# A change to a kernel

A Trainium2 kernel in Tile for eight cores. Each change is traced through the code before it is run; then its result is given, and at the end why.

## The inputs

From the reference program:

~~~python
kernel_name = 'mk_seq_preln_d1_jaxref_r8_27af44'
~~~

The reference program's inputs, by name, type and shape, before any split over the cores:

~~~text
L0_attn_x: bfloat16 [8, 256, 128]
L0_attn_W_xproj: bfloat16 [96, 128]
L0_attn_W_dt: bfloat16 [128, 64]
L0_attn_b_dt: bfloat16 [128]
L0_attn_A_log: bfloat16 [128, 16]
L0_attn_D: bfloat16 [128]
L0_ffn_router_weight: bfloat16 [8, 128]
L0_ffn_ff_pre_act_weight: bfloat16 [8, 512, 128]
L0_ffn_gate_weight: bfloat16 [8, 512, 128]
L0_ffn_ff_post_act_weight: bfloat16 [8, 128, 512]
~~~

## The kernel

This version passes the check below.

~~~python
import math
from contextlib import ExitStack
import ml_dtypes
import numpy as np
import concourse.bass as bass
from concourse import mybir
from concourse.kernels.custom_comms.mesh import tile_mesh_allgather_device
BF = mybir.dt.bfloat16
F32 = mybir.dt.float32
U32 = mybir.dt.uint32
ACT = mybir.ActivationFunctionType
ALU = mybir.AluOpType
AX = mybir.AxisListType
E = mybir.EngineType
GROUPS = [list(range(8))]
CAP, EPS = 640, 1.1920929e-07
DIAG = (False, False)
BANKS = {"ra": 2, "rb": 2, "po": 2}
ORDER = """
selx2:V selx0:P bn_0:V selx3:P selx1:S ag_0:V ~11 Td:PE lnv_0:S ~1 Tw:PE exv_0:S wdtTc:S xn_0:V wBC:S ~1 wc:PE bn_1:V
expA:S Tx_0:PE ag_1:V selA2:P wcc:V lnv_1:S bdf:V xT_0:V selA1:V exv_1:S ~3 bc_0:PE z_0:PE selA0:P xn_1:V wT0:PE
bcc_0:S zm_0:V Tx_1:PE mine0:V za_0:S wT1:PE xT_1:S zx:V pe01:PE ze_0:S snd0:P mine1:V z_1:PE wT2:PE zl_0:S zm_1:V
pw01:PE dgD:P ux:V mine2:S pd01:PE dl_0:V snd1:P px01:PE dx_0:V za_1:S xi0:PE snd2:P Tr:PE ex01:S px02:PE bt01:V
selA3:P ze_1:S ~1 pd02:PE rwT:V cp02:S sc01:V pd00:PE px03:PE zl_1:S bt02:P ex02:S px00:PE cp03:S dl_1:V ~1 pd03:PE
hc01:V cy1:S cp00:S dx_1:P bc_1:PE bt03:V y01:PE sc02:V ex03:S ~1 px12:PE bt00:P bcc_1:S cp12:S ~3 px13:PE sc03:V
cy2:S hc02:P ex00:S px11:PE cp13:S ~1 pd12:PE sc00:V pd11:PE cp11:S hc03:P y02:PE px10:PE ex12:S cp10:S bt12:V ~3
pd10:PE bt13:P hc00:V y03:PE cy0:S ex11:S sc12:V ~2 y00:PE ex10:S pd13:PE bt10:P x2c0:S ex13:S bs0:V hc12:V cy3:S
tbl:S ag0:V sc13:V r00:P r10:P bt11:P h20:V sc10:V ~20 Th0:PE xi1:PE y12:PE hT0:S hc13:P ~1 g06:PE lm0:PE g01:PE
sc11:V si06:S p00:PE p05:PE si01:S hc10:P g03:PE y13:PE pc05:S lg0:V g04:PE hc11:V pc00:S mx0:V ~1 y11:PE dd0:V
y10:PE mi0:V th0:S eq0:V si03:S bs1:V p04:PE tm0:P p01:PE ag1:V tr0:V si04:S r01:P g07:PE te0:V m01:V r11:P pc04:S
g00:PE zs0:V si07:S es0:V h21:V p07:PE m04:P db0:V p06:PE ua0:V si00:S rc0:V ub0:V g05:PE m07:V Th1:PE pc06:S o01:PE
kw0:P g02:PE hT1:V si05:S c01:V p02:PE m06:P m00:V lm1:PE p12:PE si02:S g14:PE m05:V o00:PE pc12:S lg1:V m02:V g16:PE
si14:S o06:PE mx1:V p16:PE si16:S c06:V dd1:P p13:PE mi1:V g11:PE th1:S eq1:V c00:S m16:V tm1:P g13:PE pc13:S cn:PE
o02:PE tr1:V cnc:S a00:PE si11:S p03:PE te1:V csd:P c02:V es1:P o05:PE ua1:P zs1:V si13:S m03:V p11:PE o04:PE x2c1:S
g12:PE m13:P pc11:S db1:V c05:V p10:PE rc1:V ub1:V si12:S c04:V o16:PE kw1:V p14:PE pc10:S c16:V o03:PE m11:P m12:V
g10:PE c03:S o13:PE m14:V si10:S g15:PE o12:PE c13:V si15:S p15:PE m10:V o14:PE c12:V g17:PE m15:V c14:S a03:PE
o11:PE si17:S o10:PE c11:V a14:PE p17:PE fin0:V c10:S o15:PE m17:V o07:PE c15:S a10:PE c07:V a15:PE o17:PE fin1:V
send0:P c17:V cs:V send1:P cm:V cf:V
"""
def input_shard_spec():
    s = ("core_a", "core_b", "hbm")
    return {
        "L0_attn_x": (s, None, None),
        "L0_ffn_ff_pre_act_weight": (s, None, None),
        "L0_ffn_gate_weight": (s, None, None),
        "L0_ffn_ff_post_act_weight": (s, None, None),
    }
def kernel(tc, ins, outs):
    nc = tc.nc
    bf = lambda a: np.ascontiguousarray(np.asarray(a).astype(ml_dtypes.bfloat16))
    p = np.arange(128)
    sely_d = nc.inline_tensor(bf((p // 16)[:, None] == np.arange(8)[None, :]), "c_sely")
    toks_d = nc.inline_tensor(np.arange(2048, dtype=np.float32), "c_toks")
    x, out = ins["L0_attn_x"], outs[0]
    V, S, P, T = nc.vector, nc.scalar, nc.gpsimd, nc.tensor
    with ExitStack() as st:
        cst = st.enter_context(tc.sbuf_pool(name="cst", bufs=1))
        wk = st.enter_context(tc.sbuf_pool(name="wk", bufs=3))
        ps = st.enter_context(tc.psum_pool(name="ps", bufs=1))
        sb = lambda shape, dt, name: cst.tile(shape, dt, name=name)
        bank = lambda tag, shape=(128, 512), dt=F32, bufs=2: ps.tile(list(shape), dt, tag=tag, name=tag, bufs=bufs)
        x_sb = sb([128, 2, 128], BF, "x_sb")
        ident = sb([128, 128], BF, "ident")
        sely = sb([128, 8], BF, "sely")
        sel = sb([128, 2048], BF, "sel")
        wx = sb([96, 128], BF, "wx")
        wdt = sb([128, 64], BF, "wdt")
        alog = sb([128, 16], BF, "alog")
        bdt = sb([128, 1], BF, "bdt")
        dcol = sb([128, 1], BF, "dcol")
        rw = sb([8, 128], BF, "rw")
        wraw = [sb([128, 4, 128], BF, f"wraw{q}") for q in range(3)]
        mine = [sb([128, 512], BF, f"mine{q}") for q in range(3)]
        wall = [sb([128, 8, 512], BF, f"wall{q}") for q in range(3)]
        outb = [sb([128, 128], BF, f"outb{j}") for j in range(2)]
        oall = [sb([32, 8, 4, 128], BF, f"oall{j}") for j in range(2)]
        SP = nc.sync
        xv = x[0].rearrange("(j p) d -> j p d", p=128)
        SP.dma_start(x_sb[:, 0, :], xv[0])
        S.dma_start(wdt[:], ins["L0_attn_W_dt"][:, :])
        S.preload_act_table_set("natural_log_exp_and_others")
        SP.dma_start(wx[:], ins["L0_attn_W_xproj"][:, :])
        S.dma_start(x_sb[:, 1, :], xv[1])
        SP.dma_start(alog[:], ins["L0_attn_A_log"][:, :])
        S.dma_start(bdt[:], ins["L0_attn_b_dt"][:].rearrange("(p o) -> p o", o=1))
        w1, wg, w2 = (ins["L0_ffn_ff_pre_act_weight"], ins["L0_ffn_gate_weight"], ins["L0_ffn_ff_post_act_weight"])
        SP.dma_start(wraw[0][:], wg[0].rearrange("(c p) h -> p c h", p=128))
        SP.dma_start(wraw[1][:], w1[0].rearrange("(c p) h -> p c h", p=128))
        SP.dma_start(wraw[2][:].rearrange("p a b -> p (a b)"), w2[0])
        SP.dma_start(sely[:], sely_d[:, :])
        SP.dma_start(dcol[:], ins["L0_attn_D"][:].rearrange("(p o) -> p o", o=1))
        SP.dma_start(rw[:], ins["L0_ffn_router_weight"][:, :])
        mytok = sb([128, 2], F32, "mytok")
        SP.dma_start(mytok[:], toks_d[bass.ds(SP.partition_id() * 256, 256)].rearrange("(j p) -> p j", p=128))
        ones = sb([128, 1], BF, "ones")
        cnt = sb([1, 32], F32, "cnt")
        pick = sb([128, 2, 2, 8], BF, "pick")
        call = sb([1, 8, 32], F32, "call")
        csum = sb([1, 8], F32, "csum")
        cmax = sb([1, 1], F32, "cmax")
        over = sb([1, 1], mybir.dt.int32, "over")
        cs = st.enter_context(ExitStack())
        cc = cs.enter_context(tc.collective(replica_groups=GROUPS, shared_outs=[t[:] for t in wall + oall + [call]], sems=4))
        cs.enter_context(tc.manual_schedule(engines={E.DVE, E.Activation, E.Pool, E.PE, E.SP}))
        P.memset(ones[:], 1.0)
        junk = sb([128, 256], BF, "junk")
        V.memset(junk[:], 0.0)
        idf = sb([128, 128], F32, "idf")
        P.iota(idf[:], [[1, 128]], base=0, channel_multiplier=-1, allow_small_or_imprecise_dtypes=True)
        iot = sb([128, 8], F32, "iot")
        P.iota(iot[:], [[1, 8]], base=0, channel_multiplier=0, allow_small_or_imprecise_dtypes=True)
        epst = sb([128, 1], F32, "epst")
        V.memset(epst[:], 1e-5)
        mhalf = sb([128, 1], F32, "mhalf")
        V.memset(mhalf[:], -0.5)
        dA = [[sb([128, 4, 128 + 2 * j], F32, f"dA{j}_{u}") for u in range(4)] for j in range(2)]
        bt = [[sb([128, 4, 128 + 2 * j], BF, f"bt{j}_{u}") for u in range(4)] for j in range(2)]
        for u in range(4):
            V.memset(dA[0][u][:, :, 0:1], 0.0)
            V.memset(dA[1][u][:, :, 0:2], 0.0)
            V.memset(bt[1][u][:, :, 0:1], 0.0)
        V.tensor_scalar(ident[:], idf[:], 0.0, None, ALU.is_equal)
        xln = sb([128, 2, 128], BF, "xln")
        xlnT = sb([128, 256], BF, "xlnT")
        xs = [xlnT[:, 0:128], xlnT[:, 128:256]]
        rstd = [sb([128, 1], F32, f"rstd{j}") for j in range(2)]
        mv = [sb([128, 2], F32, f"mv{j}") for j in range(2)]
        wdtT = sb([64, 128], BF, "wdtT")
        wBC = sb([128, 2, 8, 16], BF, "wBC")
        wcomb = sb([128, 128], BF, "wcomb")
        expA = sb([128, 16], BF, "expA")
        bdf = sb([128, 1], F32, "bdf")
        selA = [sb([128, 32, 16], BF, f"selA{u}") for u in range(4)]
        delta = [sb([128, 128], BF, f"delta{j}") for j in range(2)]
        dx = [sb([128, 128], BF, f"dx{j}") for j in range(2)]
        bc8 = [sb([128, 2, 128], BF, f"bc8{j}") for j in range(2)]
        zc = [sb([128, 128], F32, f"zc{j}") for j in range(2)]
        zr = [sb([128, 128], (BF, F32)[j], f"zr{j}") for j in range(2)]
        zu = [sb([128, 128], BF, "zu0"), zc[1]]
        zx, ux = sb([128, 128], BF, "zx"), sb([128, 128], BF, "ux")
        rwT = sb([128, 8], BF, "rwT")
        diagD = sb([128, 128], BF, "diagD")
        dxr = [[sb([128, 4, 128], BF, f"dxr{j}_{u}") for u in range(4)] for j in range(2)]
        py = [bank(f"py{j}", bufs=1) for j in range(2)]
        fl = lambda t: t[:].rearrange("p a b -> p (a b)")
        v4 = lambda t: t[:].rearrange("p (a b) -> p a b", a=4)
        hs = [[sb([128, 4, 128 + 2 * j], BF, f"h{j}_{u}") for u in range(4)] for j in range(2)]
        hcs = [[sb([128, 4, 128], BF, f"hc{j}_{u}") for u in range(4)] for j in range(2)]
        x2 = [sb([128, 128], F32, f"x2{j}") for j in range(2)]
        h2 = [sb([128, 128], BF, f"h2{j}") for j in range(2)]
        h2T = [sb([128, 128], BF, f"h2T{j}") for j in range(2)]
        kw8 = [sb([128, 8], F32, f"kw8{j}") for j in range(2)]
        acc = [sb([128, 128], F32, f"acc{j}") for j in range(2)]
        diag = [sb([128, 1024], BF, f"diag{j}") if DIAG[j] else None for j in range(2)]
        h2k = [sb([128, 1024], BF, f"h2k{j}") if DIAG[j] else None for j in range(2)]
        bcast = lambda j, k: bc8[j][:, k, :].unsqueeze(1).broadcast_to([128, 4, 128])
        small = (("b1", 6), ("bst", 6), ("mv", 2), ("rs", 1), ("lg", 8), ("m8", 8), ("dl", 8), ("th", 8), ("tb", 8), ("ex", 8),
                 ("nm", 1), ("nm1", 1), ("zs", 1), ("es", 1), ("den", 1), ("t1", 8))
        L = [{n: sb([128, k], F32, f"{n}{j}") for n, k in small} for j in range(2)]
        for j in range(2):
            L[j]["tp"] = sb([128, 2, 8], F32, f"tp{j}")
        ix = [sb([128, 8], U32, f"ix{j}") for j in range(2)]
        eng = {"V": V, "S": S, "P": P}
        cpy = lambda e, o, i: S.copy(o, i) if e == "S" else eng[e].tensor_copy(o, i)
        pt = {}
        ops = {}
        op = lambda name, fn, alloc=None: ops.__setitem__(name, (fn, alloc))
        wide = ((128, 1024), BF)
        op("Td", lambda b: T.transpose(b[:64, :128], wdt[:], ident[:]), ("ra", *wide))
        op("Tw", lambda b: T.transpose(b[:, :96], wx[:], ident[:96, :96]), ("rb", *wide))
        op("wdtTc", lambda e: cpy(e, wdtT[:], pt["Td"][:64, :128]))
        op("wc", lambda b: T.matmul(b[:, :128], wx[0:64, :], wdtT[:], start=True, stop=True), ("po",))
        op("wcc", lambda e: cpy(e, wcomb[:], pt["wc"][:, :128]))
        op("wBC", lambda e: cpy(e, wBC[:], pt["Tw"][:, 64:96].rearrange("p (k n) -> p k n", k=2).unsqueeze(2).broadcast_to([128, 2, 8, 16])))
        op("expA", lambda e: S.activation(expA[:], alog[:], ACT.Exp))
        op("bdf", lambda e: cpy(e, bdf[:], bdt[:]))
        for u in range(4):
            op(f"selx{u}", lambda e, u=u: cpy(e, sel[:, u * 512 : (u + 1) * 512].rearrange("p (a b) -> p a b", b=16),
                                              ident[:, u * 32 : (u + 1) * 32].unsqueeze(2).broadcast_to([128, 32, 16])))
        op("dgD", lambda e: eng[e].tensor_tensor(diagD[:], ident[:], dcol[:].broadcast_to([128, 128]), ALU.mult))
        for u in range(4):
            op(f"selA{u}", lambda e, u=u: eng[e].tensor_tensor(
                selA[u][:], ident[:, u * 32 : (u + 1) * 32].unsqueeze(2).broadcast_to([128, 32, 16]),
                expA[:].unsqueeze(1).broadcast_to([128, 32, 16]), ALU.mult))
        def front(j):
            d = L[j]
            op(f"bn_{j}", lambda e: V.bn_stats(d["b1"][:], x_sb[:, j, :]))
            op(f"ag_{j}", lambda e: V.bn_aggr(mv[j][:], d["b1"][:]))
            op(f"lnv_{j}", lambda e: S.activation(rstd[j][:], mv[j][:, 1:2], ACT.Ln, bias=epst[:]))
            op(f"exv_{j}", lambda e: S.activation(rstd[j][:], rstd[j][:], ACT.Exp, scale=-0.5))
            op(f"xm_{j}", lambda e: eng[e].tensor_scalar(d["nm1"][:], mv[j][:, 0:1], -1.0, rstd[j][:], ALU.mult, ALU.mult))
            op(f"xn_{j}", lambda e: S.activation(xln[:, j, :], x_sb[:, j, :], ACT.Identity, bias=d["nm1"][:], scale=rstd[j][:]) if e == "S" else V.tensor_scalar(xln[:, j, :], x_sb[:, j, :], mv[j][:, 0:1], rstd[j][:], ALU.subtract, ALU.mult))
            op(f"Tx_{j}", lambda b: T.transpose(b[:, :128], xln[:, j, :], ident[:]), ("rb", *wide))
            op(f"xT_{j}", lambda e: cpy(e, xs[j], pt[f"Tx_{j}"][:, :128]))
            op(f"z_{j}", lambda b: T.matmul(b[:, :128], wcomb[:], xs[j], start=True, stop=True), ("po",))
            op(f"za_{j}", lambda e: S.activation(zc[j][:], pt[f"z_{j}"][:, :128], ACT.Abs, bias=bdf[:]))
            op(f"zm_{j}", lambda e: S.activation(zr[j][:], pt[f"z_{j}"][:, :128], ACT.Relu, bias=bdf[:]) if e == "S" else
               V.tensor_scalar(zr[j][:], pt[f"z_{j}"][:, :128], bdf[:], 0.0, ALU.add, ALU.max))
            op(f"ze_{j}", lambda e: S.activation(zc[j][:], zc[j][:], ACT.Exp, scale=-1.0))
            op(f"zl_{j}", lambda e: S.activation(zu[j][:], zc[j][:], ACT.Ln, bias=1.0))
            op(f"dl_{j}", lambda e: eng[e].tensor_tensor(delta[j][:], zr[j][:], zu[j][:], ALU.add))
            op(f"dx_{j}", lambda e: eng[e].tensor_tensor(dx[j][:], delta[j][:], xs[j], ALU.mult))
            def bcmm(b):
                for k in range(2):
                    T.matmul(b[:, k * 128 : (k + 1) * 128], wBC[:, k].rearrange("p a b -> p (a b)"), xs[j], start=True, stop=True)
            op(f"bc_{j}", bcmm, ("rb",))
            op(f"bcc_{j}", lambda e: cpy(e, fl(bc8[j]), pt[f"bc_{j}"][:, :256]))
            def res():
                T.matmul(py[j][:, :128], ident[:], x_sb[:, j, :], start=True, stop=False)
                T.matmul(py[j][:, :128], xs[j], diagD[:], start=False, stop=False)
            op(f"xi{j}", res)
        for j in range(2):
            front(j)
        winc = [None] * 3
        def weights(q):
            def wtr(b):
                for c in range(4):
                    T.transpose(b[:, c * 128 : (c + 1) * 128], wraw[q][:, c, :], ident[:])
            op(f"wT{q}", wtr, ("rb" if q == 1 else "ra", *wide))
            op(f"mine{q}", lambda e: cpy(e, mine[q][:], pt[f"wT{q}"][:, :512]))
            def snd(e):
                winc[q] = cc.remote_dma_broadcast_einops(wall[q][:], mine[q][:], remote_sem=cc.sems[0], repeat="R p f -> S p R f")
                if q == 2:
                    cc.wait_inc(cc.sems[0], sum(winc), acquire=[w[:] for w in wall])
            op(f"snd{q}", snd)
        for q in range(3):
            weights(q)
        op("Tr", lambda b: T.transpose(b[:, :8], rw[:], ident[:8, :8]), ("po", *wide))
        op("rwT", lambda e: cpy(e, rwT[:], pt["Tr"][:, :8]))
        op("zx", lambda e: eng[e].tensor_tensor(zx[:], zr[0][:], xs[0], ALU.mult))
        op("ux", lambda e: V.tensor_tensor(ux[:], zu[0][:], xs[0], ALU.mult))
        def term(dst, w, src, k):
            for i in range(4):
                T.matmul(dst[:, i * 128 : (i + 1) * 128], w[:, i * 128 : (i + 1) * 128], src[:], start=k == 0 and i == 0, stop=k == 1 and i == 3)
        sA1, sX1 = selA[1][:].rearrange("p a b -> p (a b)"), sel[:, 512:1024]
        op("pe01", lambda b: term(b, sA1, zr[0], 0), ("ra",))
        op("pw01", lambda b: term(b, sX1, zx, 0), ("rb",))
        def unit(j, u):
            def pd(b):
                for k in range(4):
                    T.matmul(b[:, k * 128 : (k + 1) * 128], selA[u][:, k * 8 : (k + 1) * 8, :].rearrange("p a b -> p (a b)"), delta[j][:], start=True, stop=True)
            def pdx(b):
                for k in range(4):
                    i = 4 * u + k
                    T.matmul(b[:, k * 128 : (k + 1) * 128], sel[:, i * 128 : (i + 1) * 128], dx[j][:], start=True, stop=True)
            def ymm():
                last = not DIAG[j] and sum(f"y{j}{v}" in done for v in range(4)) == 3
                for k in range(4):
                    i = 4 * u + k
                    T.matmul(py[j][:, i * 8 : (i + 1) * 8], hcs[j][u][:, k, :], sely[:], start=False, stop=last and k == 3)
            if (j, u) == (0, 1):
                def second(n, w, src):
                    pt[n] = pt["pe01" if n == "pd01" else "pw01"]
                    term(pt[n], w, src, 1)
                op("pd01", lambda: second("pd01", sA1, zu[0]))
                op("px01", lambda: second("px01", sX1, ux))
            else:
                op(f"pd{j}{u}", pd, ("ra",))
                op(f"px{j}{u}", pdx, ("rb",))
            op(f"ex{j}{u}", lambda e: S.activation(dA[j][u][:, :, 1 + j :], v4(pt[f"pd{j}{u}"])[:, :, 1 - j :], ACT.Exp, scale=-1.0))
            op(f"cp{j}{u}", lambda e: cpy(e, fl(dxr[j][u]), pt[f"px{j}{u}"][:]))
            op(f"bt{j}{u}", lambda e: eng[e].tensor_tensor(
                bt[j][u][:, :, 2 * j :], dxr[j][u][:] if f"cp{j}{u}" in done else v4(pt[f"px{j}{u}"]), bcast(j, 0), ALU.mult))
            op(f"sc{j}{u}", lambda e: V.tensor_tensor_scan(fl(hs[j][u]), fl(dA[j][u]), fl(bt[j][u]), 0.0, ALU.mult, ALU.add))
            if j == 0:
                op(f"cy{u}", lambda e: cpy(e, bt[1][u][:, :, 1:2], hs[0][u][:, :, 127:128]))
            op(f"hc{j}{u}", lambda e: eng[e].tensor_tensor(hcs[j][u][:], hs[j][u][:, :, 2 * j :], bcast(j, 1), ALU.mult))
            op(f"y{j}{u}", ymm)
        for j in range(2):
            for u in range(4):
                unit(j, u)
        def route(j):
            d = L[j]
            res = lambda: py[j][:, :128]
            op(f"bs{j}", lambda e: V.bn_stats(d["bst"][:], res()))
            op(f"ag{j}", lambda e: V.bn_aggr(d["mv"][:], d["bst"][:]))
            def r0(e):
                if e == "S":
                    S.activation(d["rs"][:], d["mv"][:, 1:2], ACT.Ln, bias=epst[:])
                else:
                    P.tensor_tensor(d["rs"][:], d["mv"][:, 1:2], epst[:], ALU.add)
            def r1(e):
                if e == "S":
                    S.activation(d["rs"][:], d["rs"][:], ACT.Exp, scale=-0.5)
                else:
                    P.tensor_tensor(d["rs"][:], d["rs"][:], mhalf[:], ALU.pow)
            op(f"r0{j}", r0)
            op(f"r1{j}", r1)
            op(f"x2c{j}", lambda e: cpy(e, x2[j][:], res()))
            op(f"nm{j}", lambda e: eng[e].tensor_scalar(d["nm"][:], d["mv"][:, 0:1], -1.0, d["rs"][:], ALU.mult, ALU.mult))
            op(f"h2{j}", lambda e: S.activation(h2[j][:], res(), ACT.Identity, bias=d["nm"][:], scale=d["rs"][:]) if e == "S" else V.tensor_scalar(h2[j][:], res(), d["mv"][:, 0:1], d["rs"][:], ALU.subtract, ALU.mult))
            op(f"Th{j}", lambda b: T.transpose(b[:, :128], h2[j][:], ident[:]), ("po", *wide))
            op(f"hT{j}", lambda e: cpy(e, h2T[j][:], pt[f"Th{j}"][:, :128]))
            op(f"lm{j}", lambda b: T.matmul(b[:, :8], h2T[j][:], rwT[:], start=True, stop=True), ("po",))
            op(f"lg{j}", lambda e: cpy(e, d["lg"][:], pt[f"lm{j}"][:, :8]))
            op(f"mx{j}", lambda e: V.max(d["m8"][:], d["lg"][:]))
            op(f"mi{j}", lambda e: V.max_index(ix[j][:], d["m8"][:], d["lg"][:]))
            b28 = [128, 2, 8]
            op(f"eq{j}", lambda e: eng[e].tensor_tensor(
                pick[:, j], iot[:].unsqueeze(1).broadcast_to(b28), ix[j][:, 0:2].unsqueeze(2).broadcast_to(b28), ALU.is_equal))
            op(f"dd{j}", lambda e: eng[e].tensor_tensor(d["dl"][:], d["m8"][:], d["m8"][:, 0:1].broadcast_to([128, 8]), ALU.subtract))
            op(f"th{j}", lambda e: S.activation(d["th"][:], d["dl"][:], ACT.Tanh, scale=0.5))
            op(f"tm{j}", lambda e: eng[e].tensor_scalar(d["tb"][:], d["th"][:], -1.0, 1.0, ALU.mult, ALU.add))
            op(f"tr{j}", lambda e: V.reciprocal(d["tb"][:], d["tb"][:]))
            op(f"te{j}", lambda e: eng[e].tensor_scalar(d["ex"][:], d["tb"][:], 2.0, -1.0, ALU.mult, ALU.add))
            op(f"zs{j}", lambda e: V.reduce_sum(d["zs"][:], d["ex"][:], AX.X))
            op(f"es{j}", lambda e: eng[e].tensor_tensor(d["es"][:], d["ex"][:, 0:1], d["ex"][:, 1:2], ALU.add))
            op(f"db{j}", lambda e: V.scalar_tensor_tensor(d["den"][:], d["zs"][:], EPS * EPS, d["es"][:], ALU.mult, ALU.max))
            op(f"ua{j}", lambda e: eng[e].tensor_tensor(d["tp"][:], pick[:, j], d["ex"][:, 0:2].unsqueeze(2).broadcast_to(b28), ALU.mult))
            op(f"ub{j}", lambda e: eng[e].tensor_tensor(d["t1"][:], d["tp"][:, 0, :], d["tp"][:, 1, :], ALU.add))
            op(f"rc{j}", lambda e: V.reciprocal(d["den"][:], d["den"][:]))
            op(f"kw{j}", lambda e: eng[e].tensor_tensor(kw8[j][:], d["t1"][:], d["den"][:].broadcast_to([128, 8]), ALU.mult))
        for j in range(2):
            route(j)
        def count(b):
            T.matmul(b[:1, :32], ones[:], pick[:].rearrange("p j k e -> p (j k e)"), start=True, stop=True)
        def csend(e):
            inc = cc.remote_dma_broadcast_einops(call[:], cnt[:], remote_sem=cc.sems[3], repeat="R p f -> S p R f")
            cc.wait_inc(cc.sems[3], inc, acquire=[call[:]])
        op("cn", count, ("po",))
        op("cnc", lambda e: cpy(e, cnt[:], pt["cn"][:1, :32]))
        op("csd", csend)
        op("cs", lambda e: V.reduce_sum(csum[:], call[:].rearrange("p r (g e) -> p e (r g)", e=8), AX.X))
        op("cm", lambda e: V.reduce_max(cmax[:], csum[:], AX.X))
        op("cf", lambda e: V.tensor_scalar(over[:], cmax[:], float(CAP), None, ALU.is_gt))
        op("tbl", lambda e: S.preload_act_table(ACT.Silu))
        sg = [[sb([128, 512], BF, f"sg{j}{e}") for e in range(8)] for j in range(2)]
        pr = {(j, e): sb([128, 512], BF, f"pr{j}{e}") for j in range(2) for e in range(8) if f"pc{j}{e}" in ORDER}
        act = [[sb([128, 512], BF, f"act{j}{e}") for e in range(8)] for j in range(2)]
        ev = {(j, e): sb([128, 128], BF, f"ev{j}{e}") for j in range(2) for e in range(8) if f"c{j}{e}:S" in ORDER}
        chained = [False, False]
        def expert(j, x):
            def mm(b, w, src):
                for c in range(4):
                    T.matmul(b[:, c * 128 : (c + 1) * 128], wall[w][:, x, c * 128 : (c + 1) * 128], src, start=True, stop=True)
            op(f"g{j}{x}", lambda b: mm(b, 0, h2T[j][:]), ("ra",))
            op(f"si{j}{x}", lambda e: S.activation(sg[j][x][:], pt[f"g{j}{x}"][:], ACT.Silu))
            op(f"p{j}{x}", lambda b: mm(b, 1, h2k[j][:, x * 128 : (x + 1) * 128] if DIAG[j] else h2T[j][:]), ("rb",))
            op(f"pc{j}{x}", lambda e: cpy(e, pr[j, x][:], pt[f"p{j}{x}"][:]))
            op(f"m{j}{x}", lambda e: eng[e].tensor_tensor(act[j][x][:], pr[j, x][:] if f"pc{j}{x}" in done else pt[f"p{j}{x}"][:], sg[j][x][:], ALU.mult))
            ch = lambda c: slice(c * 128, (c + 1) * 128)
            if DIAG[j]:
                op(f"dg{j}{x}", lambda e: S.activation(diag[j][:, ch(x)], ident[:], ACT.Copy, scale=kw8[j][:, x : x + 1]) if e == "S" else
                   eng[e].tensor_scalar(diag[j][:, ch(x)], ident[:], kw8[j][:, x : x + 1], None, ALU.mult))
                if x < 2:
                    f4 = slice(x * 512, (x + 1) * 512)
                    op(f"hk{j}{x}", lambda b: T.matmul(b[:], h2[j][:], diag[j][:, f4], start=True, stop=True), ("rb",))
                    op(f"kc{j}{x}", lambda e: cpy(e, h2k[j][:, f4], pt[f"hk{j}{x}"][:]))
                def post():
                    last = sum(f"o{j}{v}" in done for v in range(8)) == 7
                    for c in range(4):
                        T.matmul(py[j][:, :128], act[j][x][:, ch(c)], wall[2][:, x, ch(c)], start=False, stop=last and c == 3)
                op(f"o{j}{x}", post)
            else:
                def post(b):
                    for c in range(4):
                        T.matmul(b[:, :128], act[j][x][:, ch(c)], wall[2][:, x, ch(c)], start=c == 0, stop=c == 3)
                op(f"o{j}{x}", post, ("po",))
                def comb(e):
                    o, k = pt[f"o{j}{x}"][:, :128], kw8[j][:, x : x + 1]
                    if e == "S":
                        S.activation(ev[j, x][:], o, ACT.Copy, scale=k)
                    elif x == 7:
                        V.scalar_tensor_tensor(outb[j][:], o, k, acc[j][:], ALU.mult, ALU.add)
                    else:
                        V.scalar_tensor_tensor(acc[j][:], o, k, acc[j][:] if chained[j] else x2[j][:], ALU.mult, ALU.add)
                        chained[j] = True
                def addup():
                    k, n = sum(f"a{j}{v}" in done for v in range(8)), sum(f"a{j}{v}:" in ORDER for v in range(8))
                    T.matmul(py[j][:, 128:256], ident[:], ev[j, x][:], start=k == 0, stop=k == n - 1)
                op(f"c{j}{x}", comb)
                op(f"a{j}{x}", addup)
        def send(j):
            def go(e):
                inc = cc.remote_dma_broadcast_einops(oall[j][:], outb[j][:], remote_sem=cc.sems[1 + j], repeat="R (p q) f -> S p R q f", sizes=dict(q=4))
                cc.wait_inc(cc.sems[1 + j], inc, acquire=[oall[j][:]])
                SP.dma_start(out.rearrange("b (j p q) d -> j p b q d", p=32, q=4)[j], oall[j][:])
            if DIAG[j]:
                op(f"fin{j}", lambda e: cpy(e, outb[j][:], py[j][:, :128]))
            else:
                op(f"fin{j}", lambda e: V.tensor_tensor(acc[j][:], acc[j][:] if chained[j] else x2[j][:], py[j][:, 128:256], ALU.add))
            op(f"send{j}", go)
        for j in range(2):
            for x in range(8):
                expert(j, x)
            send(j)
        done = set()
        for word in ORDER.split():
            if word[0] == "~":
                for _ in range(int(word[1:])):
                    T.matmul(py[0 if "xi1" in done else 1][:, 256:512], junk[:, :128], junk[:], start=True, stop=True)
                continue
            name, _, e = word.partition(":")
            fn, alloc = ops[name]
            if alloc:
                tag, *how = alloc
                pt[name] = bank(tag, *how, bufs=BANKS[tag])
                fn(pt[name])
            elif e == "PE":
                fn()
            else:
                fn(e)
            done.add(name)
        flag = nc.values_load(over[:1, :1], min_val=0, max_val=1)
        cs.close()
        with tc.If(flag > 0), tc.sbuf_pool(name="fb", bufs=1) as fp:
            fb = lambda shape, dt, name: fp.tile(shape, dt, name=name)
            wloc = nc.dram_tensor("wloc", [8, 256], F32)
            wgat = nc.dram_tensor("wgat", [8, 8, 256], F32)
            row = fb([128, 8, 2, 256], F32, "row")
            hit = sel[:].rearrange("p (r t) -> p r t", r=8)
            ctok = row[:, :4].rearrange("p r e t -> p (r e t)")
            P.iota(ctok, [[1, 2048]], base=0, channel_multiplier=0, allow_small_or_imprecise_dtypes=True)
            w8 = fb([128, 2, 8], F32, "w8")
            sw = fb([128, 2, 8], F32, "sw")
            before = [fb([128, 8, 256], BF, f"before{j}") for j in range(2)]
            outf, gall = fb([128, 256], BF, "outf"), fb([128, 8, 256], BF, "gall")
            den, fsel = fb([128, 2], F32, "fden"), fb([128, 2, 8], F32, "fsel")
            rk, ws = fb([128, 2], F32, "rk"), fb([128, 1], F32, "ws")
            for j in range(2):
                d = L[j]
                V.scalar_tensor_tensor(den[:, j : j + 1], d["zs"][:], EPS, d["es"][:], ALU.mult, ALU.max)
                V.reciprocal(den[:, j : j + 1], den[:, j : j + 1])
                V.tensor_tensor(fsel[:, j, :], pick[:, j, 0, :], pick[:, j, 1, :], ALU.add)
                V.tensor_scalar(fsel[:, j, :], fsel[:, j, :], -1.0, None, ALU.add)
                V.tensor_scalar(sw[:, j, :], d["t1"][:], den[:, j : j + 1], None, ALU.mult)
                V.tensor_tensor(w8[:, j, :], sw[:, j, :], fsel[:, j, :], ALU.add)
                V.tensor_scalar(fl(before[j]), ctok, mytok[:, j : j + 1], None, ALU.is_lt)
            with nc.allow_non_contiguous_dma("routing weights, token-major to expert-major"):
                for j in range(2):
                    SP.dma_start(wloc[:, j * 128 : (j + 1) * 128].rearrange("e p -> p e"), w8[:, j, :])
            tile_mesh_allgather_device(tc, wgat[:], wloc[:], replica_groups=GROUPS)
            for e in range(8):
                if e % 2 == 0:
                    src = wgat[:, e : e + 2, :].rearrange("r e t -> r (e t)").unsqueeze(0)
                    SP.dma_start(row[:].rearrange("p r e t -> p r (e t)"), src.broadcast_to([128, 8, 512]))
                r = row[:, :, e % 2, :]
                for j in range(2):
                    me = w8[:, j, e : e + 1]
                    V.tensor_scalar(hit, r, me, None, ALU.is_gt)
                    V.reduce_sum(rk[:, 0:1], sel[:], AX.X)
                    V.scalar_tensor_tensor(hit, r, me, before[j][:], ALU.is_equal, ALU.mult)
                    V.reduce_sum(rk[:, 1:2], sel[:], AX.X)
                    V.tensor_tensor(rk[:, 0:1], rk[:, 0:1], rk[:, 1:2], ALU.add)
                    V.tensor_scalar(rk[:, 0:1], rk[:, 0:1], float(CAP), None, ALU.is_lt)
                    V.tensor_tensor(sw[:, j, e : e + 1], sw[:, j, e : e + 1], rk[:, 0:1], ALU.mult)
            for j in range(2):
                V.reduce_sum(ws[:], sw[:, j, :], AX.X)
                V.tensor_scalar(ws[:], ws[:], EPS, None, ALU.max)
                V.reciprocal(ws[:], ws[:])
                V.tensor_scalar(sw[:, j, :], sw[:, j, :], ws[:], None, ALU.mult)
                for e in range(8):
                    bg, bp, bo = bank("ra"), bank("rb"), bank("po")
                    sgt, at = sg[j][e], act[j][e]
                    for c in range(4):
                        ch = slice(c * 128, (c + 1) * 128)
                        T.matmul(bg[:, ch], wall[0][:, e, ch], h2T[j][:], start=True, stop=True)
                        T.matmul(bp[:, ch], wall[1][:, e, ch], h2T[j][:], start=True, stop=True)
                    S.activation(sgt[:], bg[:], ACT.Silu)
                    V.tensor_tensor(at[:], bp[:], sgt[:], ALU.mult)
                    for c in range(4):
                        ch = slice(c * 128, (c + 1) * 128)
                        T.matmul(bo[:, :128], at[:, ch], wall[2][:, e, ch], start=c == 0, stop=c == 3)
                    dst = outf[:, j * 128 : (j + 1) * 128] if e == 7 else x2[j][:]
                    V.scalar_tensor_tensor(dst, bo[:, :128], sw[:, j, e : e + 1], x2[j][:], ALU.mult, ALU.add)
            tile_mesh_allgather_device(tc, gall[:], outf[:], "R p f -> S p R f", replica_groups=GROUPS)
            SP.dma_start(out.rearrange("b (j p) d -> p b j d", p=128), gall[:].rearrange("p b (j d) -> p b j d", j=2))
~~~

## The check

Each version is built for the chip and then run in the instruction-level simulator with its race detector on. The run must end, and the outputs must be finite and agree with the reference within bounds. A version can fail by a data race, a semaphore race, a deadlock, NaN or inf, wrong values, a read of memory that it has not written, or a refusal by the build. The simulator fills memory that was never written with NaN and refuses most reads of bytes that still belong to an earlier tile. Tile gives a tile its slot at its first write; tiles of one tag take their slots in the order in which the code first writes them, while other ready work may be reordered; a deadlock over slots is found when the kernel is built.

## Change 1, to the kernel above

~~~diff
--- before.py
+++ after.py
@@ -15,27 +15,26 @@
 GROUPS = [list(range(8))]
 CAP, EPS = 640, 1.1920929e-07
 DIAG = (False, False)
-BANKS = {"ra": 2, "rb": 2, "po": 2}
 ORDER = """
-selx2:V selx0:P bn_0:V selx3:P selx1:S ag_0:V ~11 Td:PE lnv_0:S ~1 Tw:PE exv_0:S wdtTc:S xn_0:V wBC:S ~1 wc:PE bn_1:V
-expA:S Tx_0:PE ag_1:V selA2:P wcc:V lnv_1:S bdf:V xT_0:V selA1:V exv_1:S ~3 bc_0:PE z_0:PE selA0:P xn_1:V wT0:PE
-bcc_0:S zm_0:V Tx_1:PE mine0:V za_0:S wT1:PE xT_1:S zx:V pe01:PE ze_0:S snd0:P mine1:V z_1:PE wT2:PE zl_0:S zm_1:V
-pw01:PE dgD:P ux:V mine2:S pd01:PE dl_0:V snd1:P px01:PE dx_0:V za_1:S xi0:PE snd2:P Tr:PE ex01:S px02:PE bt01:V
-selA3:P ze_1:S ~1 pd02:PE rwT:V cp02:S sc01:V pd00:PE px03:PE zl_1:S bt02:P ex02:S px00:PE cp03:S dl_1:V ~1 pd03:PE
-hc01:V cy1:S cp00:S dx_1:P bc_1:PE bt03:V y01:PE sc02:V ex03:S ~1 px12:PE bt00:P bcc_1:S cp12:S ~3 px13:PE sc03:V
-cy2:S hc02:P ex00:S px11:PE cp13:S ~1 pd12:PE sc00:V pd11:PE cp11:S hc03:P y02:PE px10:PE ex12:S cp10:S bt12:V ~3
-pd10:PE bt13:P hc00:V y03:PE cy0:S ex11:S sc12:V ~2 y00:PE ex10:S pd13:PE bt10:P x2c0:S ex13:S bs0:V hc12:V cy3:S
-tbl:S ag0:V sc13:V r00:P r10:P bt11:P h20:V sc10:V ~20 Th0:PE xi1:PE y12:PE hT0:S hc13:P ~1 g06:PE lm0:PE g01:PE
-sc11:V si06:S p00:PE p05:PE si01:S hc10:P g03:PE y13:PE pc05:S lg0:V g04:PE hc11:V pc00:S mx0:V ~1 y11:PE dd0:V
-y10:PE mi0:V th0:S eq0:V si03:S bs1:V p04:PE tm0:P p01:PE ag1:V tr0:V si04:S r01:P g07:PE te0:V m01:V r11:P pc04:S
-g00:PE zs0:V si07:S es0:V h21:V p07:PE m04:P db0:V p06:PE ua0:V si00:S rc0:V ub0:V g05:PE m07:V Th1:PE pc06:S o01:PE
-kw0:P g02:PE hT1:V si05:S c01:V p02:PE m06:P m00:V lm1:PE p12:PE si02:S g14:PE m05:V o00:PE pc12:S lg1:V m02:V g16:PE
-si14:S o06:PE mx1:V p16:PE si16:S c06:V dd1:P p13:PE mi1:V g11:PE th1:S eq1:V c00:S m16:V tm1:P g13:PE pc13:S cn:PE
-o02:PE tr1:V cnc:S a00:PE si11:S p03:PE te1:V csd:P c02:V es1:P o05:PE ua1:P zs1:V si13:S m03:V p11:PE o04:PE x2c1:S
-g12:PE m13:P pc11:S db1:V c05:V p10:PE rc1:V ub1:V si12:S c04:V o16:PE kw1:V p14:PE pc10:S c16:V o03:PE m11:P m12:V
-g10:PE c03:S o13:PE m14:V si10:S g15:PE o12:PE c13:V si15:S p15:PE m10:V o14:PE c12:V g17:PE m15:V c14:S a03:PE
-o11:PE si17:S o10:PE c11:V a14:PE p17:PE fin0:V c10:S o15:PE m17:V o07:PE c15:S a10:PE c07:V a15:PE o17:PE fin1:V
-send0:P c17:V cs:V send1:P cm:V cf:V
+selx1:V selx2:P bn_0:V selx3:P ag_0:V ~11 Td:PE0 lnv_0:S selx0:P ~1 Tw:PE0 wdtTc:V exv_0:S xn_0:V ~1 wc:PE0 wBC:S
+bn_1:V expA:S ~1 Tx_0:PE1 wcc:V selA3:P ag_1:V selA1:V xT_0:S lnv_1:S ~2 z_0:PE1 bdf:V bc_0:PE0 exv_1:S zm_0:S xn_1:V
+selA2:P wT0:PE1 za_0:S bcc_0:V Tx_1:PE1 pe01:PE0 mine0:V ze_0:S wT1:PE0 xT_1:S zx:V selA0:P zl_0:S wT2:PE1 mine1:S
+ux:V z_1:PE0 pd01:PE dl_0:V mine2:V za_1:S pw01:PE1 snd0:P ex01:S Tr:PE1 dx_0:V px01:PE zm_1:V dgD:P px03:PE0 ze_1:S
+bt01:V pd02:PE1 rwT:S snd1:P cp03:S pd03:PE0 xi0:PE snd2:P sc01:V ex02:S px02:PE1 bt03:P bc_1:PE0 cp02:S pd00:PE1
+zl_1:S px00:PE1 bt02:V bcc_1:S dl_1:P cy1:S hc01:V cp00:S sc02:V dx_1:P ~3 y01:PE ex03:S bt00:P px13:PE0 px12:PE1
+ex00:S pd12:PE0 sc03:V cp13:S pd13:PE1 cy2:P hc02:P ex12:S px11:PE0 ex13:S sc00:V pd11:PE0 cp12:S hc03:P pd10:PE1
+y02:PE cy3:S px10:PE1 ex10:S bt12:V hc00:V cp10:S bt13:P ~2 y03:PE cy0:V sc12:V y00:PE ex11:S x2c0:S tbl:S bt10:P
+bs0:V hc12:V ag0:V sc13:V r00:P cp11:S r10:P bt11:P h20:V sc10:V ~25 Th0:PE0 xi1:PE y12:PE hT0:S hc13:P ~1 p05:PE1
+g07:PE1 sc11:V pc05:S p03:PE0 g01:PE0 si07:S lm0:PE1 hc10:P p04:PE1 y13:PE si01:S lg0:V g03:PE1 hc11:V pc04:S mx0:V
+g04:PE0 dd0:V mi0:V y10:PE th0:S y11:PE eq0:V si03:S p00:PE1 tm0:V bs1:V tr0:V si04:S ag1:V ~1 g06:PE1 m03:V te0:P
+r01:P pc00:S es0:P g02:PE0 r11:P x2c1:V p01:PE0 si06:S zs0:V ua0:V m04:P db0:V p02:PE1 h21:V si02:S o03:PE0 m01:V
+Th1:PE1 g00:PE1 pc02:S g05:PE0 rc0:V hT1:V ub0:P p06:PE0 si00:S kw0:V m02:P p13:PE1 c03:V o04:PE1 si05:S m06:V
+g13:PE1 pc13:S lm1:PE0 g16:PE0 m05:V m00:P p16:PE0 lg1:S si13:S c04:V o02:PE0 mx1:V o06:PE1 dd1:V pc16:S mi1:V c02:V
+g14:PE1 m13:P eq1:V p07:PE1 th1:S c06:V si16:S cn:PE0 p10:PE0 tm1:V tr1:V si14:S o05:PE1 cnc:V te1:V m16:V g12:PE0
+csd:P pc10:S o00:PE0 es1:P zs1:V c05:V ua1:P g10:PE1 db1:V ub1:P si12:S c00:V o01:PE1 rc1:V p12:PE0 m07:V si10:S
+kw1:P g11:PE0 o16:PE0 pc12:S c01:V g15:PE1 m10:V o07:PE1 si11:S m12:P c16:V p14:PE1 fin0:V si15:S p11:PE0 c07:V
+o10:PE0 pc14:S m11:V g17:PE0 send0:P o13:PE1 c10:S p15:PE1 m14:P si17:S c13:V o11:PE0 m15:V a10:PE o12:PE1 c11:S
+p17:PE0 c12:S a11:PE o15:PE0 m17:V o14:PE1 c15:S a12:PE c14:V ~1 a15:PE o17:PE0 fin1:V c17:V cs:V send1:P cm:V cf:V
 """
 def input_shard_spec():
     s = ("core_a", "core_b", "hbm")
@@ -58,7 +57,7 @@
         wk = st.enter_context(tc.sbuf_pool(name="wk", bufs=3))
         ps = st.enter_context(tc.psum_pool(name="ps", bufs=1))
         sb = lambda shape, dt, name: cst.tile(shape, dt, name=name)
-        bank = lambda tag, shape=(128, 512), dt=F32, bufs=2: ps.tile(list(shape), dt, tag=tag, name=tag, bufs=bufs)
+        bank = lambda tag, shape=(128, 512), dt=F32: ps.tile(list(shape), dt, tag=tag, name=tag, bufs=1)
         x_sb = sb([128, 2, 128], BF, "x_sb")
         ident = sb([128, 128], BF, "ident")
         sely = sb([128, 8], BF, "sely")
@@ -141,7 +140,7 @@
         rwT = sb([128, 8], BF, "rwT")
         diagD = sb([128, 128], BF, "diagD")
         dxr = [[sb([128, 4, 128], BF, f"dxr{j}_{u}") for u in range(4)] for j in range(2)]
-        py = [bank(f"py{j}", bufs=1) for j in range(2)]
+        py = [bank(f"py{j}") for j in range(2)]
         fl = lambda t: t[:].rearrange("p a b -> p (a b)")
         v4 = lambda t: t[:].rearrange("p (a b) -> p a b", a=4)
         hs = [[sb([128, 4, 128 + 2 * j], BF, f"h{j}_{u}") for u in range(4)] for j in range(2)]
@@ -394,7 +393,7 @@
             fn, alloc = ops[name]
             if alloc:
                 tag, *how = alloc
-                pt[name] = bank(tag, *how, bufs=BANKS[tag])
+                pt[name] = bank(tag + e[2], *how)
                 fn(pt[name])
             elif e == "PE":
                 fn()
@@ -450,7 +449,7 @@
                 V.reciprocal(ws[:], ws[:])
                 V.tensor_scalar(sw[:, j, :], sw[:, j, :], ws[:], None, ALU.mult)
                 for e in range(8):
-                    bg, bp, bo = bank("ra"), bank("rb"), bank("po")
+                    bg, bp, bo = (bank(f"{n}{e % 2}") for n in ("ra", "rb", "po"))
                     sgt, at = sg[j][e], act[j][e]
                     for c in range(4):
                         ch = slice(c * 128, (c + 1) * 128)
~~~

### Trace

1. The hunks, in order.
 - `BANKS` goes and `ORDER` is rewritten. This touches every engine queue, every PSUM tag, and the set of `a`, `c`, `pc` and `cp` words that runs.
 - `bank` loses its `bufs` argument; each tag has one slot.
 - `py` is allocated as `bank(f"py{j}")`, still one slot each.
 - The driver uses `bank(tag + e[2], *how)`, so tags become ra0, ra1, rb0, rb1, po0, po1.
 - The fallback takes `bank(f"{n}{e % 2}")`.

2. Is PSUM overbooked? Six tags of one slot plus py0 and py1 make 8 banks of 2 KiB. The Trainium skill's PSUM page gives 8 banks per partition, so the pool is exactly full. The fallback uses the same six tag names and adds none.

3. Does each word reach the right call form? An op with `alloc` needs a digit, since `e[2]` indexes "PE0". Td, Tw, wc, Tx, z, bc, wT, pe01, pw01, Tr, pd, px, Th, lm, cn, g, p and o all carry one. Ops without `alloc` must be bare: `pd01:PE`, `px01:PE`, `xi0:PE`, `xi1:PE`, the y words and `a10:PE a11:PE a12:PE a15:PE` are. No `fn(e)` call is made with a stray "PE0".

4. Can a one-slot tag deadlock? It cannot if every reader of the old tile comes earlier in `ORDER` than the new tile on the tag. First trips:
 - ra0: Td (read by wdtTc), then pe01 (read by ex01), then pd03 (ex03), pd12 (ex12), pd11 (ex11).
 - ra1: wT0 (mine0), wT2 (mine2), pd02 (ex02), pd00 (ex00), pd13 (ex13), pd10 (ex10).
 - rb0: Tw (wBC), bc_0 (bcc_0), wT1 (mine1), px03 (cp03), bc_1 (bcc_1), px13 (cp13), px11 (cp11).
 - rb1: Tx_0 (xT_0), Tx_1 (xT_1), pw01 (bt01, as `cp01` is no word), px02 (cp02), px00 (cp00), px12 (cp12), px10 (cp10).
 - po0: wc (wcc), z_1 (za_1, zm_1), Th0 (hT0). po1: z_0 (zm_0, za_0), Tr (rwT), lm0 (lg0).
 In each case the reader's word precedes the next allocation.

5. The same for the middle and the end.
 - ra0: g01 (si01), g04 (si04), g02 (si02), g05 (si05), g16 (si16), g12 (si12), g11 (si11), g17.
 - ra1: g07, g03, g06, g00, g13, g14, g10, g15, each followed by its si before the next.
 - rb0: p03 (m03), p01 (m01), p06 (m06), p16 (pc16), p10 (pc10), p12 (pc12), p11 (m11), p17.
 - rb1: p05 (pc05), p04 (pc04), p00 (pc00), p02 (pc02), p13 (pc13), p07 (m07), p14 (pc14), p15 (m15).
 - po0: o03 (c03), lm1 (lg1), o02 (c02), cn (cnc), o00 (c00), o16 (c16), o10 (c10), o11 (c11), o15 (c15), o17.
 - po1: Th1 (hT1), o04 (c04), o06 (c06), o05 (c05), o01 (c01), o07 (c07), o13 (c13), o12 (c12), o14 (c14).
 No slot cycle is found.

6. Does GpSimd ever touch PSUM? The P words bt03, bt00, bt13, bt10 and bt11 each follow their `cp`, so they read `dxr`. m04, m02, m13, m12 and m14 each follow their `pc`. cy2 and dl_1 are SBUF only. Legal.

7. Are producers ahead of readers on the moved front words? zm_0:S follows bdf:V; pe01 follows zm_0 and selA1; pw01 follows zx and selx1; px03 follows dx_0 and selx3; xi0 follows dgD. The scans sc12, sc13, sc10 and sc11 follow cy2, cy3, cy0 and cy1. h20 follows r10, and cn follows eq0 and eq1. These hold.

8. Do the junk matmuls disturb an accumulation? They use `start=True` into `py[0 if "xi1" in done else 1][:, 256:512]`. Before xi1 they hit py1, which holds nothing yet. After it they hit py0, whose y chain ended at y00. The last `~1`, between c14 and a15, lands in py0, while the a1 chain is in py1. No partial sum is cleared.

9. The set of `a` words. The old `ORDER` had a00 and a03 for j = 0, fed by `c00:S` and `c03:S`. The new combines for j = 0 are, in order, c03:V, c04:V, c02:V, c06:V, c05:V, c00:V, c01:V, c07:V. None is on S, and no `a00` to `a07` word exists. For j = 1, c10, c11, c12 and c15 are on S and a10, a11, a12, a15 all run, with n = 4.

10. Does fin0 depend on an a0 word? It is still `V.tensor_tensor(acc[j][:], acc[j][:] if chained[j] else x2[j][:], py[j][:, 128:256], ALU.add)`, and `fin0:V` is in the new order after c16. It is guarded only by `DIAG[j]`, which is False. So it reads columns 128 to 255 of py0.

11. Who writes those columns?
 - `res` writes `py[j][:, :128]`.
 - `ymm` writes `i * 8` to `(i + 1) * 8` with i from 0 to 15, so columns 0 to 127.
 - The junk writes 256 to 511.
 - `addup` writes 128 to 256, but only for j = 1 here.
 - No memset touches py0, and its tag has no earlier tile.
 Columns 128 to 255 of py0 are therefore never written. A `start=True` matmul clears bits only, not data: the PSUM page says bytes of the zero region that are not written keep what they held.

12. Consequence: fin0 adds 128 partitions × 128 columns of never-written PSUM (NaN in the simulator) into acc0. c07 then puts acc0 into `outb[0]` and send0 broadcasts it. No branch or schedule avoids this.

13. Remaining places, briefly. send0 follows c07 in `ORDER` and send1 follows c17. `pr` goes from 8 tiles to 9 of 1 KiB, a small growth. The substring test `c{j}{e}:S` also matches `pc00:S`, which only makes unused `ev` tiles. fin1 reads py1[:, 128:256] after a15 closed the chain.

14. Weighing: slots, engines and order all close, so the build should succeed. The certain fault is fin0's read of py0[:, 128:256] with no a0 word left to write it. It is first a read of memory never written; NaN in the output is its consequence and the likeliest alternative label. The forecast is a failure by that read.

Verdict before the run: it reads memory that it has not written, or goes out of bounds (chance of passing: 3 in 100).

### Result

The version read memory that it had not written, or went out of bounds.

~~~text
concourse.bass_interp.WorkerFailure: Worker process crashed during simulation: 1 (exit code 1), 2 (exit code 1), 3 (exit code 1), 4 (exit code 1), 5 (exit code 1), 6 (exit code 1), 7 (exit code 1), 8 (exit code 1)
Worker 1 raised RuntimeError: Attempt to read data for psum tensor py0_233 (id: 1) accessed memory that's uninitialized
(The other workers' errors are in this exception's `raised`, and on stderr.)
~~~

## Trying a fix

Steps 9 to 12 found this: `fin0:V` reads columns 128 to 255 of py0, the tensor printed as `py0_233` (id: 1), after the `a00` and `a03` words went. All 8 workers crash; worker 1's error is the one printed. The leftover word has nothing to add.

~~~diff
--- before.py
+++ after.py
@@ -33,5 +33,5 @@
 g14:PE1 m13:P eq1:V p07:PE1 th1:S c06:V si16:S cn:PE0 p10:PE0 tm1:V tr1:V si14:S o05:PE1 cnc:V te1:V m16:V g12:PE0
 csd:P pc10:S o00:PE0 es1:P zs1:V c05:V ua1:P g10:PE1 db1:V ub1:P si12:S c00:V o01:PE1 rc1:V p12:PE0 m07:V si10:S
-kw1:P g11:PE0 o16:PE0 pc12:S c01:V g15:PE1 m10:V o07:PE1 si11:S m12:P c16:V p14:PE1 fin0:V si15:S p11:PE0 c07:V
+kw1:P g11:PE0 o16:PE0 pc12:S c01:V g15:PE1 m10:V o07:PE1 si11:S m12:P c16:V p14:PE1 si15:S p11:PE0 c07:V
 o10:PE0 pc14:S m11:V g17:PE0 send0:P o13:PE1 c10:S p15:PE1 m14:P si17:S c13:V o11:PE0 m15:V a10:PE o12:PE1 c11:S
 p17:PE0 c12:S a11:PE o15:PE0 m17:V o14:PE1 c15:S a12:PE c14:V ~1 a15:PE o17:PE0 fin1:V c17:V cs:V send1:P cm:V cf:V
~~~

Without `fin0`, nothing reads py0[:, 128:256]. The seven combines c03 to c01 on V already put x2 and seven experts into acc0, and c07 adds the eighth into `outb[0]` before send0. fin1 keeps its four a1 words. No tile or bank is added, and every one-slot tag still finds its reader earlier in `ORDER`. The remaining risk is a later race or wrong value that the crash hid; none appears in the printed order. Chance of passing: 91 in 100.

The patched version passed the check.

The run confirms that, with `fin0:V` gone, this version builds and passes with the new order, one-slot tags and fallback banks kept; it was not run on a chip. It does not show how the kernel behaves under another order. The patch cures the fault and gives up only a word with nothing to add. The `fin` lambda stays unconditional, so another `ORDER` with `fin{j}` and no `a{j}` word would repeat the fault.

## Why change 1 failed

The deciding rule, that a read such as `fin0:V`'s of never-written PSUM bytes is refused, comes from the message; who writes which columns of py0 comes from the code. Before the change `a00:PE` and `a03:PE`, fed by `c00:S` and `c03:S`, wrote columns 128 to 255 of py0 before `fin0:V` read them.

A chip would be harmed too (not run): the Trainium skill's PSUM page says that PSUM data persists across kernels, so `fin0` would add leftovers. The first kernel in a fresh process reads 0.0 there.

The trace in hindsight. The forecast was right, and steps 9 to 11 decided it. One remark in step 1 is false: the rewrite does not change the set of `c` and `cp` words, since both orders hold the same sixteen `c` words and the same seven `cp` words; their places and the engines of some `c` words change, while the sets of `a` and `pc` words do differ. Step 6 leaves out `m00:P`, which follows `pc00` and so is legal as well. Neither point touches the verdict. The recount agrees: eight j = 0 combines, all on V; four `a1` words; six one-slot tags plus two `py` banks make 8; 9 `pc` tiles against 8. Step 12's NaN would only arise if the read were let through; the simulator refused the read itself, as step 14 ranked it. The failing run already showed that the slots of steps 4 and 5 build. The patched version's pass shows that no later word hid a second fault that the check finds.

To carry over. When a reordered schedule string drops optional words, list each word that still reads what they wrote, and check whether its emission depends on their presence.
